# A change to a kernel

A Trainium2 kernel in raw Bass. Each change is traced through the code before it is run; then its result is given, and at the end why.

## The inputs

From the reference program:

~~~python
kernel_name = 'mk_seq_postln_d1_jaxref_r8_0a2040'
~~~

The reference program's inputs, by name, type and shape:

~~~text
L0_attn_x: float32 [8, 512, 128]
L0_attn_wq: float32 [128, 128]
L0_attn_w_down: float32 [128, 64]
L0_attn_wk_up: float32 [64, 128]
L0_attn_wv_up: float32 [64, 128]
L0_attn_wo: float32 [128, 128]
L0_ffn_norm_weight: float32 [128]
L0_ffn_router_w: float32 [8, 128]
L0_ffn_sw1: float32 [128, 512]
L0_ffn_sb1: float32 [512]
L0_ffn_sw2: float32 [512, 128]
L0_ffn_sb2: float32 [128]
L0_ffn_ew1: float32 [8, 128, 512]
L0_ffn_eb1: float32 [8, 512]
L0_ffn_ew2: float32 [8, 512, 128]
L0_ffn_eb2: float32 [8, 128]
~~~

## The kernel

This version passes the check below. Parts that the changes do not touch are left out, as marked.

~~~python
from contextlib import ExitStack
import numpy as np
import concourse.bass as bass
from concourse import mybir
F32 = mybir.dt.float32
BF16 = mybir.dt.bfloat16
F32R = mybir.dt.float32r
U32 = mybir.dt.uint32
ACT = mybir.ActivationFunctionType
ALU = mybir.AluOpType
AXIS_X = mybir.AxisListType.X
P = 128
N_HEAD = 16
PAGE = 32
ROPE_THETA = 10000.0
TOPK = 2
LN_EPS = 1e-5
RMS_EPS = 1e-8
TOPK_EPS = 1e-6
HALF = 64
PARTS = 3
TERMS = [(0, 0), (0, 1), (0, 2), (1, 0), (1, 1), (2, 0)]
MASK_BIG = -1.0e38
class Engine:
    def __init__(self, engine):
        self.engine, self.past = engine, {}
    def wait_ge(self, sem, value):
        if value > self.past.get(sem.name, 0):
            self.past[sem.name] = value
            self.engine.wait_ge(sem, value)
def due(starts, step, offset=0):
    return [b for b, first in starts.items() if first + offset == step]
def build(nc, x, xT_in, wq2, w_downT, wkv_up, wo, norm_weight, router_wT, sw1, sw2, sb2, b1T_in,
          ew1, ew2, eb2, rope_cos, rope_sin, stack_rows, identb_in, ident_in,
          before_in, prior_in, region_in, thresholds_in, upto_in, tile_index_in, token_in, out):
    B, T, E = x.shape
    L = w_downT.shape[0]
    D = E // N_HEAD
    NE, _, H = ew1.shape
    assert E == P and D == 8 and T == 512
    QT = T // P
    NT = B * QT
    HT = H // P
    NP = N_HEAD // 2
    GH = 4
    NG = N_HEAD // GH
    PPB = P // PAGE
    N_MASK = QT * (PPB - 1)
    ROWS_CONST = PARTS + N_MASK
    ROW_TERM = PARTS
    ROW_MASK = ROW_TERM + D * len(TERMS)
    DEPTH = ROW_MASK + N_MASK
    assert DEPTH <= HALF
    SCALE = 1.0 / float(np.sqrt(D))
    VW = 32
    PAIR = 2 * D
    SLOTS = 10
    LAG = 34
    NSTACK = 3
    FT = 2 * P
    ROWS = NT * P + FT
    N_TILES = NT * P * TOPK // FT + NE - 1
    MAX_E_TILES = NT * P // FT
    NPROB = 12
    N_SHARED = NT // 2
    ROW_W = E + 4
    GROUPS = B * NG
    PER_B = NG * SLOTS
    PER_H = PER_B // 2
    STEPS = GROUPS * SLOTS + LAG + 10
    PROJECT = {b: PER_B * b - 63 for b in range(B)}
    LOADS = {b: PER_B * b - 36 for b in range(B)}
    MAXIMA = {(b, half): PER_B * b + PER_H * (half + 1) for b in range(B) for half in range(2)}
    VALUES = {b: PER_B * b + 12 for b in range(B)}
    FINISH = {b: PER_B * (b + 2) for b in range(B)}
    SPLIT = {f: STEPS - 6 + 2 * f for f in range(NE + 1)}
    SHARED = {m: STEPS + 7 * m for m in range(N_SHARED)}
    PLAIN, COS, SWAPPED, SIN = (0, 12), (2, 14), (2, 15), (4, 17)
    ROPE, HIGH, REST1, MID, LOW, STORE = (5, 18), (8, 20), (10, 22), (11, 23), (12, 24), (14, 26)
    HEADS, SHARES_OF, ATTN_T, ATTN_T_OUT = (4, 6), (6, 8), 14, 16
    WO, ADD, STATS, AGGR, NORM, XN = 27, 29, (30, 32), 33, 34, 45
    XN_T, XN_T_OUT, XN_LO, ROUTER, GATE, TOKEN = 49, 51, 53, 64, 65, 43
    ABOVE, TIES, CHOOSE, RANK, PICK, SHARES, AHEAD, ROWS_OF, SCATTER = 75, 76, 77, 79, 81, 82, 83, 84, 85
    PLAN = FINISH[B - 1] + SCATTER
    LAST = SHARED[N_SHARED - 1] + 6
    spare = {}
    for step in range(PROJECT[0], LAST):
# ... lines 88 to 112 left out
    for step in range(PROJECT[0], LAST):
# ... lines 114 to 126 left out
    with ctx:
        def sb(name, shape, dt=F32, side="left"):
            return ctx.enter_context(nc.sbuf_tensor(name, shape, dt, side=side))
        def sem(name):
            return ctx.enter_context(nc.semaphore(name))
        psum = ctx.enter_context(nc.psum_tensor("psum", [P, 8, 512], F32))
        EXP_BANKS, MAX_BANKS, PV_BANK, MISC_BANKS = (0, 1, 2), (3, 4), 5, (6, 7)
        x_tok = sb("x_tok", [P, NT, E])
        ident = sb("ident", [P, P])
# ... lines 136 to 143 left out
        token = sb("token", [P, NT])
        pad = sb("pad", [P, FT // P, ROW_W])
        spill = sb("spill", [P, 3, FT // P])
        prior, ones = sb("prior", [P, P], BF16), sb("ones", [P, P], BF16)
# ... lines 148 to 151 left out
        tile_index = sb("tile_index", [P, N_TILES, NE])
        row_of = sb("row_of", [P, TOPK, NT], U32)
        minus_half = sb("minus_half", [P, QT])
        before = sb("before", [P, NE, NE])
        W = H + HT * E
        Q_WORDS = K_WORDS = NP * T // 2
        S_WORDS = Q_WORDS + K_WORDS
        recycled = sb("recycled", [P, max(2 * S_WORDS, (NE + 1) * W)])
        w_sb = recycled[:, 0:(NE + 1) * W].rearrange("p (f w) -> p f w", w=W)
        FIRST_FFNS = S_WORDS // W
        xnT_hi = sb("xnT_hi", [P, NT, P], F32R)
        xnT_lo = sb("xnT_lo", [P, NT, P], F32R)
        outT = sb("outT", [P, 2, T])
        rsum = sb("rsum", [P, 2 * N_HEAD])
        attn = sb("attn", [P, QT, E])
        attnT = sb("attnT", [P, T])
        stats = sb("stats", [P, QT, 6])
        moments = sb("moments", [P, QT, 2])
        rstd = sb("rstd", [P, QT])
        rms = sb("rms", [P, QT])
        xn = [sb(f"xn{i}", [P, QT, ROW_W]) for i in range(2)]
        xnT = sb("xnT", [P, T])
        gate = sb("gate", [P, QT, NE])
        above = sb("above", [P, QT, NE, NE])
        equal = sb("equal", [P, QT, NE, NE])
        rank = sb("rank", [P, QT, NE])
        chosen = sb("chosen", [P, 2 * QT - 1, NE], BF16)
        row_all = sb("row_all", [P, QT, NE])
        picked = sb("picked", [P, 2 * TOPK, QT, NE])
        row_f = sb("row_f", [P, TOPK, QT])
        gsum = sb("gsum", [P, QT])
        share = sb("share", [P, TOPK, QT])
        att = ExitStack()
        def asb(name, shape, dt=F32):
            return att.enter_context(nc.sbuf_tensor(name, shape, dt))
# ... lines 187 to 193 left out
        V_BLOCK = GH * VW + PAIR
# ... lines 195 to 234 left out
        scr_qk = nc.dram_tensor("scr_qk", [B, 2, PARTS, P, T], BF16, kind="Internal").ap()
        xs_dram = nc.dram_tensor("xs_dram", [NE * ROWS + FT, ROW_W], F32, kind="Internal").ap()
        ys_dram = nc.dram_tensor("ys_dram", [TOPK * NT * P + 3 * FT, E], F32, kind="Internal").ap()
        scr_m = nc.dram_tensor("scr_m", [B, 2, PARTS * N_HEAD // 2, T], BF16, kind="Internal").ap()
# ... lines 239 to 254 left out
        s_pv, s_outT = sem("pv"), sem("outT")
        s_norm, s_mom, s_first = (sem(n) for n in ("norm", "mom", "first_k"))
        s_route, s_rows = sem("route"), sem("rows")
        s_scatter = [sem(f"scatter{i}") for i in range(2)]
        s_whi, s_wlo = sem("w_hi"), sem("w_lo")
        s_plan, s_table = sem("plan"), sem("table")
        s_regend, s_pad, s_padtile, s_token = sem("region_end"), sem("pad"), sem("pad_tile"), sem("token")
# ... lines 262 to 270 left out
        pe, act, dve, pool, sp = (Engine(e) for e in (nc.tensor, nc.scalar, nc.vector, nc.gpsimd, nc.sync))
        N_LATE = 16 * 16
        N_ROWS = 16 * 6
        def pool_did(*key):
            return s_pool, pooled[key] + 1
        def spare_bank(key):
            return psum[:, MISC_BANKS[spare[key] % 2], :]
        def full(key):
            return s_full[spare[key] % 2], spare[key] // 2 + 1
        def freed(key):
            return s_free[spare[key] % 2], spare[key] // 2 + 1
        def bank_before(key):
            return s_free[spare[key] % 2], spare[key] // 2
        def load_of(b):
            return 16 * 26 * (b // NSTACK + 1)
        def maxima_of(b, half):
            return 32 * (2 * (b // NSTACK) + half + 1)
        def probs_at(G, s):
            return (G * SLOTS + s) % NPROB
        PV_PIECES = [(0, 0, 2 * P), (0, 2 * P, T), (1, P, 5 * P // 2), (1, 5 * P // 2, T), (3, 3 * P, T), (2, 2 * P, T)]
        def pv_of_slot(G, s):
            return 6 * G + (2 if s < GH else 5 if s < 2 * GH else 6)
        def exp_plan(g, s):
            if s < GH:
                return [(g * GH + (s ^ 1), 0, 0)]
            if s < 2 * GH:
                return [(g * GH + (s - GH ^ 1), 1, 0), (g * GH + (s - GH ^ 1), 3, 3 * P)]
            return [(g * GH + (2 * GH + 1 - s) + 2 * i, 2, 2 * P * i) for i in range(2)]
        def max_plan(g, s):
            if s < GH:
                return [(g * GH + s, 3, 0)]
            if s < 2 * GH:
                return [(g * GH + s - GH, 2, 0), (g * GH + s - GH, 0, 3 * P)]
            return [(g * GH + (s - 2 * GH) + 2 * i, 1, 2 * P * i) for i in range(2)]
        def scores_at(step):
            return (*divmod(step - LAG, SLOTS), *divmod(step, SLOTS))
        pair_of = lambda m: slice(2 * m, 2 * m + 2)
        rows_of = lambda dram, first: dram[bass.ds(first, FT), :].rearrange("(j p) e -> p j e", p=P)
        def after_attention(engine):
            engine.wait_ge(*full(("rank", B - 1)))
            engine.wait_ge(*freed(("router", B - 1)))
            engine.wait_ge(s_rows, B)
            engine.wait_ge(*pool_did("xn_lo", B - 1))
            engine.wait_ge(s_outT, GROUPS // 2)
        def sync_program():
            dma = nc.sync.dma_start
            def load_xT(b):
                dma(xT[b % NSTACK][:, :], xT_in[b]).then_inc(s_xT[b % NSTACK], 16)
            def place_rows(i):
                bf = lambda s, first, n: (stack_rows[s, first:first + n, :].bitcast(BF16).unsqueeze(1)
                                          .broadcast_to([n, NP, T]))
                for hp in range(2):
                    r = HALF * hp
                    dma(k_stack[i][r:r + PARTS, :, :], bf(1, 0, PARTS)).then_inc(s_rows_in[i], 16)
                    dma(k_stack[i][r + ROW_MASK:r + DEPTH, :, :], bf(1, PARTS, N_MASK)).then_inc(s_rows_in[i], 16)
                    dma(q_stack[i][r + ROW_MASK:r + DEPTH, :, :], bf(0, PARTS, N_MASK)).then_inc(s_rows_in[i], 16)
# ... lines 327 to 342 left out
            def load_weights(ffns):
                for f in ffns:
                    w1, w2 = (sw1, sw2) if f == 0 else (ew1[f - 1], ew2[f - 1])
                    dma(w_sb[:, f, 0:H], w1).then_inc(s_weights, 16)
                    dma(w_sb[:, f, H:W].rearrange("p (t o) -> p t o", o=E),
                        w2.rearrange("(t p) o -> p t o", p=P)).then_inc(s_weights, 16)
# ... lines 349 to 357 left out
            for step in range(PROJECT[0], LAST):
# ... lines 359 to 373 left out
                for b in due(VALUES, step, 2):
                    if b + NSTACK < B:
                        sp.wait_ge(*full(("values", b)))
                        load_xT(b + NSTACK)
                if step == LOADS[0] + 1:
                    place_rows(1)
                    load_xT(2)
                if step == PER_H + 5:
                    dma(ident[:, :], ident_in).then_inc(s_late, 16)
                    for dst, src in ((wo_sb[:, :], wo), (nw_col[:, :], norm_weight.rearrange("(p a) -> p a", a=1)),
                                     (rwT_raw[:, :], router_wT), (b1T[:, :], b1T_in),
                                     (b2_rows[:, 0, :],
                                      sb2.rearrange("(a n) -> a n", a=1).broadcast_to([P, E])),
                                     (b2_rows[:, 1:, :], eb2.unsqueeze(0).broadcast_to([P, NE, E])),
                                     (token[:, :], token_in), (before[:, :, :], before_in),
                                     (prior[:, :], prior_in.bitcast(BF16)), (region[:, :], region_in),
                                     (thresholds[:, :, :], thresholds_in), (upto[:, :, :], upto_in),
                                     (tile_index[:, :, :], tile_index_in)):
# ... lines 392 to 398 left out
                if step == LAG + PER_B * (B - 2):
                    sp.wait_ge(s_exp_full, PER_B * (B - 2))
                    load_weights(range(FIRST_FFNS))
                    load_weights(range(2 * FIRST_FFNS, NE + 1))
                if step == LAG + PER_B * (B - 1):
                    sp.wait_ge(s_exp_full, PER_B * (B - 1))
                    load_weights(range(FIRST_FFNS, 2 * FIRST_FFNS))
            sp.wait_ge(s_padtile, 1)
            dma(rows_of(xs_dram, NE * ROWS), pad[:, :, :]).then_inc(s_pad, 16)
            sp.wait_ge(s_regend, 1)
            for e_ in range(NE):
                first = nc.sync.value_load(region_end[0:1, e_:e_ + 1], min_val=0, max_val=NE * ROWS - FT)
                dma(rows_of(xs_dram, first), pad[:, :, :]).then_inc(s_pad, 16)
            after_attention(sp)
            for u in range(N_TILES):
                sp.wait_ge(s_table, 1)
                row = nc.sync.value_load(table[0:1, 1, u:u + 1], min_val=0, max_val=NE * ROWS)
                sp.wait_ge(s_pad, 16 * (NE + 1))
                for i in range(2):
                    sp.wait_ge(s_scatter[i], 16 * TOPK * QT * (B // 2))
                sp.wait_ge(s_turn, u - 2)
                sp.wait_ge(s_meta, 5 * (u - 2))
                dma(x_in[u % 3][:, :, :], rows_of(xs_dram, row)).then_inc(s_xs[u % 3], 16)
            for r in range(3):
                sp.wait_ge(s_ys[r], 16 * 2 * len(range(r, N_TILES, 3)))
            sp.wait_ge(s_o, N_SHARED + N_TILES)
            sp.wait_ge(s_w2, N_TILES)
            sp.wait_ge(s_wlo, NE + 1)
            for b in range(B):
                for k in range(TOPK):
# ... lines 429 to 436 left out
        def tensor_program():
# ... lines 438 to 488 left out
            def hidden(n, w, xh, xl):
                for i in range(2):
                    bank = psum[:, (2 * n + i) % 4, :]
                    pe.wait_ge(s_g, 2 * (n - 2) + i + 1)
                    for c in range(2):
                        at = slice((2 * i + c) * P, (2 * i + c + 1) * P)
                        dst = bank[:, c * FT:(c + 1) * FT]
                        mm(dst, w[:, 0, at], xh, start=True, stop=False)
                        mm(dst, w[:, 0, at], xl, start=False, stop=False)
                        ins = mm(dst, w[:, 1, at], xh, start=False, stop=True)
                    ins.then_inc(s_hid, 1)
            def project_out(n, w2):
                bank = psum[:, 4 + n % 2, :]
                pe.wait_ge(s_g, 2 * n + 2)
                pe.wait_ge(s_y, n - 1)
                for j in range(2):
                    for t4 in range(HT):
                        ins = mm(bank[:, j * P:(j + 1) * P], g_f[n % 2][:, t4, j * P:(j + 1) * P], w2[:, t4, :],
                                 start=(t4 == 0), stop=(t4 == HT - 1))
                ins.then_inc(s_o, 1)
            for step in range(PROJECT[0], LAST):
# ... lines 510 to 573 left out
                for b in due(FINISH, step, WO):
                    key = ("wo", b)
                    pe.wait_ge(*bank_before(key))
                    pe.wait_ge(*freed(("attnT", b)))
                    for j in range(QT):
                        ins = mm(spare_bank(key)[:, j * P:(j + 1) * P], attnT[:, j * P:(j + 1) * P],
                                 wo_sb[:, :], start=True, stop=True)
                    ins.then_inc(full(key)[0], 1)
                for b in due(FINISH, step, XN_T):
                    key = ("xnT", b)
                    pe.wait_ge(*bank_before(key))
                    pe.wait_ge(*pool_did("xn", b))
                    for j in range(QT):
                        ins = turn(spare_bank(key)[:, j * P:(j + 1) * P], xn[b % 2][:, j, 0:E], ident[:, :])
                    ins.then_inc(full(key)[0], 1)
                for b in due(FINISH, step, ROUTER):
                    key = ("router", b)
                    pe.wait_ge(*bank_before(key))
                    pe.wait_ge(s_setup, 1)
                    pe.wait_ge(*freed(("xnT", b)))
                    for j in range(QT):
                        ins = mm(spare_bank(key)[:, j * NE:(j + 1) * NE], xnT[:, j * P:(j + 1) * P],
                                 rwT[:, :], start=True, stop=True)
                    ins.then_inc(full(key)[0], 1)
                for b in due(FINISH, step, RANK):
                    key = ("rank", b)
# ... lines 600 to 635 left out
        def scalar_program():
            activate = nc.scalar.activation
            def relu(n, bias):
                for t4 in range(HT):
                    k, c = divmod(t4, 2)
                    act.wait_ge(s_hid, 2 * n + k + 1)
                    act.wait_ge(s_o, n - 1)
                    ins = activate(g_f[n % 2][:, t4, :], psum[:, (2 * n + k) % 4, c * FT:(c + 1) * FT],
                                   ACT.Relu, bias=bias(t4))
                    if c == 1:
                        ins.then_inc(s_g, 1)
            for step in range(PROJECT[0], LAST):
# ... lines 648 to 683 left out
                for b in due(FINISH, step, ATTN_T_OUT):
                    act.wait_ge(*full(("attnT", b)))
                    if b >= 1:
                        act.wait_ge(*full(("wo", b - 1)))
                    activate(attnT[:, :], spare_bank(("attnT", b)), ACT.Copy).then_inc(freed(("attnT", b))[0], 1)
                for b in due(FINISH, step, XN_T_OUT):
                    act.wait_ge(*full(("xnT", b)))
                    if b >= 1:
                        act.wait_ge(*pool_did("xn_lo", b - 1))
                    activate(xnT[:, :], spare_bank(("xnT", b)), ACT.Copy)
                    activate(xnT_hi[:, b * QT:(b + 1) * QT, :].rearrange("p q t -> p (q t)"),
                             spare_bank(("xnT", b)), ACT.Copy).then_inc(freed(("xnT", b))[0], 1)
                for b in due(FINISH, step, TOKEN):
                    act.wait_ge(s_late, N_LATE)
                    act.wait_ge(s_scatter[b % 2], 16 * TOPK * QT * (b // 2))
                    activate(xn[b % 2][:, :, E + 1], token[:, b * QT:(b + 1) * QT], ACT.Copy).then_inc(s_token, 1)
                for b in due(FINISH, step, GATE):
                    act.wait_ge(*full(("router", b)))
                    activate(gate[:, :, :].rearrange("p q n -> p (q n)"),
                             spare_bank(("router", b))[:, 0:QT * NE], ACT.Exp, scale=-1.0
                             ).then_inc(freed(("router", b))[0], 1)
                for f in due(SPLIT, step):
                    act.wait_ge(s_weights, 16 * 2 * (NE + 1))
# ... lines 707 to 710 left out
                    for s_ in range(2):
                        act.wait_ge(s_store[s_], 16 * B)
                    activate(w1_split[:, f, 0, :], w_sb[:, f, 0:H], ACT.Copy, scale=nw_col[:, 0:1]).then_inc(s_whi, 1)
                for m in due(SHARED, step, 1):
                    relu(m, lambda t4: b1T[:, t4:t4 + 1])
# ... lines 716 to 731 left out
        def vector_program():
# ... lines 733 to 766 left out
            for step in range(PROJECT[0], LAST):
# ... lines 768 to 826 left out
                if step == PROJECT[0] + ROPE[1]:
                    dve.wait_ge(*freed(("plain", 0, 1)))
                    dve.wait_ge(*freed(("swapped", 0, 1)))
                    v.tensor_tensor(turned[1][:, :], turned[1][:, :], raw[1][:, :], ALU.add).then_inc(s_first, 1)
                if step == PROJECT[0] + REST1[1]:
                    dve.wait_ge(s_high, 2)
                    v.tensor_tensor(raw[1][:, :], turned[1][:, :], parts[1][:, 0, :], ALU.subtract).then_inc(s_first, 1)
                    dve.wait_ge(s_first, 2)
                    v.tensor_copy(parts[1][:, 1, :], raw[1][:, :]).then_inc(s_first, 1)
                    dve.wait_ge(s_first, 3)
                    v.tensor_tensor(parts[1][:, 2, :], raw[1][:, :], parts[1][:, 1, :], ALU.subtract
                                    ).then_inc(s_first, 1)
                for c in range(2):
                    for b in due(FINISH, step, SHARES_OF[c]):
                        key = ("heads", b, c)
                        heads = spare_bank(key).rearrange("p (h c) -> p h c", c=PAIR)
                        dve.wait_ge(*full(key))
                        if c or b:
                            dve.wait_ge(*freed(("heads", b, 0) if c else ("heads", b - 1, 1)))
                        v.reciprocal(rsum[:, :], heads[:, :, D]).then_inc(s_norm, 1)
                        dve.wait_ge(s_norm, 2 * b + c + 1)
                        if b:
                            dve.wait_ge(*full(("attnT", b - 1)))
                        v.tensor_tensor(attn[:, 2 * c:2 * c + 2, :].rearrange("p j (h d) -> p (j h) d", d=D),
                                        heads[:, :, 0:D], rsum[:, :].unsqueeze(2).broadcast_to([P, 2 * N_HEAD, D]),
                                        ALU.mult).then_inc(freed(key)[0], 1)
                for b in due(FINISH, step, ADD):
                    rows = x_tok[:, b * QT:(b + 1) * QT, :]
                    dve.wait_ge(*full(("wo", b)))
                    v.tensor_tensor(rows, spare_bank(("wo", b)).rearrange("p (q e) -> p q e", q=QT), rows, ALU.add
                                    ).then_inc(freed(("wo", b))[0], 1)
                for k in range(2):
                    for b in due(FINISH, step, STATS[k]):
                        dve.wait_ge(*freed(("wo", b)))
                        if b:
                            dve.wait_ge(*pool_did("norm", b - 1, 5 + QT))
                        for j in (2 * k, 2 * k + 1):
                            v.bn_stats(stats[:, j, :], x_tok[:, b * QT + j, :]).then_inc(s_mom, 1)
                for b in due(FINISH, step, AGGR):
                    dve.wait_ge(s_mom, 2 * QT * b + QT)
                    for j in range(QT):
                        v.bn_aggr(moments[:, j, :], stats[:, j, :]).then_inc(s_mom, 1)
                for b in due(FINISH, step, ABOVE):
                    mine = gate[:, :, :].unsqueeze(3).broadcast_to([P, QT, NE, NE])
                    other = gate[:, :, :].unsqueeze(2).broadcast_to([P, QT, NE, NE])
                    dve.wait_ge(*freed(("router", b)))
                    v.tensor_scalar(gate[:, :, :], gate[:, :, :], 1.0, None, ALU.add).then_inc(s_route, 1)
                    dve.wait_ge(s_route, 19 * b + 1)
                    v.reciprocal(gate[:, :, :], gate[:, :, :]).then_inc(s_route, 1)
                    dve.wait_ge(s_route, 19 * b + 2)
                    v.tensor_tensor(above[:, :, :, :], other, mine, ALU.is_gt).then_inc(s_route, 1)
                    v.tensor_tensor(equal[:, :, :, :], other, mine, ALU.is_equal).then_inc(s_route, 1)
                for b in due(FINISH, step, TIES):
                    earlier = before[:, :, :].unsqueeze(1).broadcast_to([P, QT, NE, NE])
                    dve.wait_ge(s_route, 19 * b + 4)
                    v.tensor_tensor(equal[:, :, :, :], equal[:, :, :, :], earlier, ALU.mult).then_inc(s_route, 1)
                    dve.wait_ge(s_route, 19 * b + 5)
                    v.tensor_tensor(above[:, :, :, :], above[:, :, :, :], equal[:, :, :, :], ALU.add
                                    ).then_inc(s_route, 1)
                for b in due(FINISH, step, CHOOSE):
                    dve.wait_ge(s_route, 19 * b + 6)
                    v.tensor_reduce(rank[:, :, :], above[:, :, :, :], AXIS_X, ALU.add).then_inc(s_route, 1)
                    dve.wait_ge(s_route, 19 * b + 7)
                    v.tensor_scalar(chosen[:, QT - 1:, :], rank[:, :, :], float(TOPK), None, ALU.is_lt
                                    ).then_inc(s_route, 1)
                for b in due(FINISH, step, PICK):
                    tiles = slice(b * QT, (b + 1) * QT)
                    dve.wait_ge(s_route, 19 * b + 7)
                    for k in range(TOPK):
                        v.scalar_tensor_tensor(out=picked[:, k, :, :], in0=rank[:, :, :], scalar=float(k),
                                               in1=gate[:, :, :], op0=ALU.is_equal, op1=ALU.mult
                                               ).then_inc(s_route, 1)
                    dve.wait_ge(s_route, 19 * b + 10)
                    v.tensor_reduce(share[:, :, :], picked[:, 0:TOPK, :, :], AXIS_X, ALU.add
                                    ).then_inc(s_route, 1)
                for b in due(FINISH, step, SHARES):
                    dve.wait_ge(s_route, 19 * b + 11)
                    v.tensor_tensor(gsum[:, :], share[:, 0, :], share[:, 1, :], ALU.add).then_inc(s_route, 1)
                    dve.wait_ge(s_route, 19 * b + 12)
                    v.tensor_scalar(gsum[:, :], gsum[:, :], TOPK_EPS, None, ALU.add).then_inc(s_route, 1)
                    dve.wait_ge(s_route, 19 * b + 13)
                    v.reciprocal(gsum[:, :], gsum[:, :]).then_inc(s_route, 1)
                    dve.wait_ge(s_route, 19 * b + 14)
                    v.tensor_tensor(share[:, :, :], share[:, :, :],
                                    gsum[:, :].unsqueeze(1).broadcast_to([P, TOPK, QT]), ALU.mult
                                    ).then_inc(s_route, 1)
                for b in due(FINISH, step, AHEAD):
                    bank = spare_bank(("rank", b))
                    ahead = bank[:, 0:QT * NE].rearrange("p (q n) -> p q n", n=NE)
                    dve.wait_ge(*full(("rank", b)))
                    dve.wait_ge(s_setup, 1)
                    if b:
                        dve.wait_ge(*freed(("rank", b - 1)))
                    v.tensor_tensor(row_all[:, :, :], ahead, filled[:, :].unsqueeze(1).broadcast_to([P, QT, NE]),
                                    ALU.add).then_inc(s_route, 1)
                    dve.wait_ge(s_route, 19 * b + 16)
                    v.tensor_tensor(filled[:, :], bank[:, P:P + NE], filled[:, :], ALU.add
                                    ).then_inc(freed(("rank", b))[0], 1)
                for b in due(FINISH, step, ROWS_OF):
                    tiles = slice(b * QT, (b + 1) * QT)
                    dve.wait_ge(s_route, 19 * b + 16)
                    for k in range(TOPK):
                        v.scalar_tensor_tensor(out=picked[:, TOPK + k, :, :], in0=rank[:, :, :], scalar=float(k),
                                               in1=row_all[:, :, :], op0=ALU.is_equal, op1=ALU.mult
                                               ).then_inc(s_route, 1)
                    dve.wait_ge(s_route, 19 * b + 18)
                    v.tensor_reduce(row_f[:, :, :], picked[:, TOPK:, :, :], AXIS_X, ALU.add).then_inc(s_route, 1)
                    dve.wait_ge(s_route, 19 * b + 19)
                    v.tensor_copy(row_of[:, :, tiles], row_f[:, :, :])
                    v.tensor_copy(xn[b % 2][:, :, E], row_f[:, 0, :])
                    v.tensor_copy(xn[b % 2][:, :, E + 2], share[:, 0, :])
                    v.tensor_tensor(xn[b % 2][:, :, E + 3], share[:, 1, :], share[:, 0, :], ALU.subtract
                                    ).then_inc(s_rows, 1)
                for f in due(SPLIT, step, 1):
                    dve.wait_ge(s_whi, f + 1)
# ... lines 942 to 944 left out
                for m in due(SHARED, step, 4):
                    dve.wait_ge(s_o, m + 1)
                    dve.wait_ge(*pool_did("xn", m // 2))
                    v.tensor_tensor(x_tok[:, pair_of(m), :],
                                    psum[:, 4 + m % 2, 0:FT].rearrange("p (j e) -> p j e", j=2),
                                    x_tok[:, pair_of(m), :], ALU.add).then_inc(s_y, 1)
                if step == PLAN:
                    plan_tiles()
# ... lines 953 to 1029 left out
        def gpsimd_program():
# ... lines 1031 to 1038 left out
            for step in range(PROJECT[0], LAST):
# ... lines 1040 to 1065 left out
                for b in due(FINISH, step, NORM):
# ... lines 1067 to 1074 left out
                    for j in range(QT):
                        pool.wait_ge(s_pool, pooled["norm", b, 2 + j])
                        g.tensor_scalar(x_tok[:, b * QT + j, :], x_tok[:, b * QT + j, :], moments[:, j, 0:1],
                                        rstd[:, j:j + 1], ALU.subtract, ALU.mult).then_inc(s_pool, 1)
                    pool.wait_ge(s_pool, pooled["norm", b, 2 + QT])
                    g.tensor_tensor(rms[:, :], rstd[:, :], rstd[:, :], ALU.mult).then_inc(s_pool, 1)
                    pool.wait_ge(s_pool, pooled["norm", b, 3 + QT])
                    g.tensor_tensor(rms[:, :], rms[:, :], var, ALU.mult).then_inc(s_pool, 1)
                    pool.wait_ge(s_pool, pooled["norm", b, 4 + QT])
                    g.tensor_scalar(rms[:, :], rms[:, :], RMS_EPS, None, ALU.add).then_inc(s_pool, 1)
                    pool.wait_ge(s_pool, pooled["norm", b, 5 + QT])
                    g.tensor_tensor(rms[:, :], rms[:, :], minus_half[:, :], ALU.pow).then_inc(s_pool, 1)
                for b in due(FINISH, step, XN):
                    pool.wait_ge(s_pool, pooled["xn", b])
                    pool.wait_ge(s_scatter[b % 2], 16 * TOPK * QT * (b // 2))
                    g.tensor_tensor(xn[b % 2][:, :, 0:E], x_tok[:, b * QT:(b + 1) * QT, :],
                                    rms[:, :].unsqueeze(2).broadcast_to([P, QT, E]), ALU.mult).then_inc(s_pool, 1)
                for b in due(FINISH, step, XN_LO):
                    flat = lambda a: a[:, b * QT:(b + 1) * QT, :].rearrange("p q t -> p (q t)")
                    pool.wait_ge(s_pool, pooled["xn_lo", b])
                    pool.wait_ge(*freed(("xnT", b)))
                    g.tensor_tensor(flat(xnT_lo), xnT[:, :], flat(xnT_hi).bitcast(F32), ALU.subtract
                                    ).then_inc(s_pool, 1)
                for n in range(TOPK * QT):
                    for b in due(FINISH, step, SCATTER + 2 * n):
                        j, k = divmod(n, TOPK)
                        pool.wait_ge(s_rows, b + 1)
                        pool.wait_ge(s_token, b + 1)
                        g.indirect_dma_start(
                            xs_dram, bass.IndirectOffsetOnAxis(row_of[:, k, b * QT + j:b * QT + j + 1], 0),
                            xn[b % 2][:, j, :], None).then_inc(s_scatter[b % 2], 16)
            for u in range(N_TILES):
                pool.wait_ge(s_ready, u + 1)
                pool.wait_ge(s_meta, 5 * u + 5)
                for j in range(2):
                    g.indirect_dma_start(ys_dram, bass.IndirectOffsetOnAxis(y_row[u % 3][:, j:j + 1], 0),
                                         y_out[u % 3][:, j, :], None).then_inc(s_ys[u % 3], 16)
                if u < B:
                    pool.wait_ge(s_pool, len(pooled))
                    pool.wait_ge(s_bias, u)
                    pool.wait_ge(s_y, N_SHARED)
                    g.tensor_tensor(x_tok[:, u * QT:(u + 1) * QT, :], x_tok[:, u * QT:(u + 1) * QT, :],
                                    b2_rows[:, 0:1, :].broadcast_to([P, QT, E]), ALU.add).then_inc(s_bias, 1)
            for b in range(B):
                of_b = slice(b * QT, (b + 1) * QT)
# ... lines 1120 to 1130 left out
_INS = ["L0_attn_x", "L0_attn_xT", "L0_attn_wq2", "L0_attn_w_downT", "L0_attn_wkv_up", "L0_attn_wo",
        "L0_ffn_norm_weight", "L0_ffn_router_wT", "L0_ffn_sw1", "L0_ffn_sw2", "L0_ffn_sb2", "L0_ffn_b1T",
        "L0_ffn_ew1", "L0_ffn_ew2", "L0_ffn_eb2"]
def columns(E):
    pair, half, d = np.meshgrid(np.arange(N_HEAD // 2), np.arange(2), np.arange(E // N_HEAD), indexing="ij")
    return (pair * 2 * (E // N_HEAD) + half * (E // N_HEAD) + d).transpose(1, 2, 0).ravel()
def laid_out(inputs):
    x, wq, wk, wo = (inputs[f"L0_attn_{n}"] for n in ("x", "wq", "wk_up", "wo"))
    E = x.shape[2]
# ... lines 1140 to 1151 left out
def shape_constants(T, E, n_expert, n_token):
    D = E // N_HEAD
# ... lines 1154 to 1159 left out
    rope_cos = np.ascontiguousarray(cos[:, pair].T)
    rope_sin = np.ascontiguousarray((sin[:, pair] * sign).T)
# ... lines 1162 to 1169 left out
    stack_rows = bf16(np.stack([np.concatenate([np.zeros((PARTS, T)), mask_q]),
                                np.concatenate([-np.ones((PARTS, T)), mask_k])]))
    e = np.arange(n_expert)
    n_rows = n_token + 2 * P
    wide = lambda a: np.ascontiguousarray(np.broadcast_to(a.astype(np.float32), (P,) + a.shape))
    prior = bf16(np.triu(np.ones((P, P)), 1))
    n_tiles = n_token * TOPK // (2 * P) + n_expert - 1
    thresholds = np.broadcast_to(2 * P * np.arange(n_token // (2 * P)), (n_expert, n_token // (2 * P)))
    tile_index = np.broadcast_to(np.arange(n_tiles)[:, None], (n_tiles, n_expert))
    return [rope_cos, rope_sin, stack_rows, bf16(np.eye(P)), np.eye(P, dtype=np.float32), wide(e[None, :] < e[:, None]),
            prior, wide(e * n_rows), wide(thresholds), wide(e[None, :] <= e[:, None]), wide(tile_index),
            np.arange(n_token, dtype=np.float32).reshape(-1, P).T]
def kernel(**inputs):
    import numpy as _np
    import concourse.bacc as _bacc
    from concourse import mybir as _mybir
    from concourse.bass_utils import run_bass_kernel_spmd as _run
    nc = _bacc.Bacc("TRN2", target_bir_lowering=False, num_devices=1)
    arrays, args = {}, []
    def give(name, a):
        a = _np.ascontiguousarray(a)
        arrays[name] = a
        args.append(nc.dram_tensor(name, a.shape, _mybir.dt.from_np(a.dtype), kind="ExternalInput").ap())
    given = laid_out(inputs)
    for name in _INS:
        give(f"in_{name}", given[name])
    B, T, E = inputs["L0_attn_x"].shape
    for i, a in enumerate(shape_constants(T, E, inputs["L0_ffn_ew1"].shape[0], B * T)):
        give(f"const_{i}", a)
    args.append(nc.dram_tensor("out", (B, T, E), F32, kind="ExternalOutput").ap())
    build(nc, *args)
    r = _run(nc, [arrays], core_ids=[0])
    return r.results[0]["out"]
~~~

## The check

Each version is built for the chip and then run in the instruction-level simulator with its race detector on. The run must end, and the outputs must be finite and agree with the reference within bounds. A version can fail by a data race, a semaphore race, a deadlock, NaN or inf, wrong values, a read of memory that it has not written, or a refusal by the build. The simulator fills memory that was never written with NaN and refuses most reads of bytes that still belong to an earlier tile.

## Change 1, to the kernel above

~~~diff
--- before.py
+++ after.py
@@ -29,7 +29,8 @@
             self.past[sem.name] = value
             self.engine.wait_ge(sem, value)
 def due(starts, step, offset=0):
-    return [b for b, first in starts.items() if first + offset == step]
+    of = lambda b: offset if isinstance(offset, int) else offset[max(0, b + 3 - len(starts))]
+    return [b for b, first in starts.items() if first + of(b) == step]
 def build(nc, x, xT_in, wq2, w_downT, wkv_up, wo, norm_weight, router_wT, sw1, sw2, sb2, b1T_in,
           ew1, ew2, eb2, rope_cos, rope_sin, stack_rows, identb_in, ident_in,
           before_in, prior_in, region_in, thresholds_in, upto_in, tile_index_in, token_in, out):
@@ -69,19 +70,25 @@
     PER_H = PER_B // 2
     STEPS = GROUPS * SLOTS + LAG + 10
     PROJECT = {b: PER_B * b - 63 for b in range(B)}
-    LOADS = {b: PER_B * b - 36 for b in range(B)}
+    LOADS = {b: PER_B * b - 32 for b in range(B)}
     MAXIMA = {(b, half): PER_B * b + PER_H * (half + 1) for b in range(B) for half in range(2)}
     VALUES = {b: PER_B * b + 12 for b in range(B)}
     FINISH = {b: PER_B * (b + 2) for b in range(B)}
     SPLIT = {f: STEPS - 6 + 2 * f for f in range(NE + 1)}
     SHARED = {m: STEPS + 7 * m for m in range(N_SHARED)}
     PLAIN, COS, SWAPPED, SIN = (0, 12), (2, 14), (2, 15), (4, 17)
-    ROPE, HIGH, REST1, MID, LOW, STORE = (5, 18), (8, 20), (10, 22), (11, 23), (12, 24), (14, 26)
-    HEADS, SHARES_OF, ATTN_T, ATTN_T_OUT = (4, 6), (6, 8), 14, 16
-    WO, ADD, STATS, AGGR, NORM, XN = 27, 29, (30, 32), 33, 34, 45
-    XN_T, XN_T_OUT, XN_LO, ROUTER, GATE, TOKEN = 49, 51, 53, 64, 65, 43
-    ABOVE, TIES, CHOOSE, RANK, PICK, SHARES, AHEAD, ROWS_OF, SCATTER = 75, 76, 77, 79, 81, 82, 83, 84, 85
-    PLAN = FINISH[B - 1] + SCATTER
+    ROPE, HIGH, REST1, MID, LOW, STORE = (5, 19), (8, 23), (10, 25), (11, 26), (12, 27), (14, 29)
+    HEADS, SHARES_OF = ((4, 4, 0), (6, 6, 1)), (8, 8, 2)
+    ATTN_T, ATTN_T_OUT, WO, ADD = (14, 14, 5), (16, 16, 6), (24, 24, 12), (26, 26, 13)
+    STATS, AGGR, NORM, XN = ((27, 27, 14), (28, 28, 14)), (30, 30, 15), (46, 46, 16), (55, 55, 17)
+    XN_T, XN_T_OUT, XN_LO = (66, 66, 40), (68, 68, 41), (98, 71, 43)
+    ROUTER, GATE, TOKEN = (76, 76, 47), (77, 77, 48), (73, 73, 45)
+    SIGMOID, ABOVE, EQUAL = ((83, 78, 49), (84, 78, 49)), (85, 79, 50), (86, 79, 50)
+    TIES, SUM, ORDER, CHOOSE = (87, 80, 51), (89, 80, 51), (90, 81, 52), (91, 81, 52)
+    PICK, SHARES, RANK = ((92, 82, 53), (93, 82, 53)), ((94, 83, 54), (95, 83, 54)), (96, 83, 61)
+    AHEAD, ROWS_OF, ROW, META = (98, 85, 62), ((102, 86, 63), (103, 86, 63)), (104, 87, 64), (105, 87, 64)
+    SCATTER = [(106 + 2 * n, 88 + 2 * n, 65 + 2 * n) for n in range(TOPK * QT)]
+    PLAN = FINISH[B - 1] + META[2] + 1
     LAST = SHARED[N_SHARED - 1] + 6
     spare = {}
     for step in range(PROJECT[0], LAST):
@@ -152,7 +159,7 @@
         tile_index = sb("tile_index", [P, N_TILES, NE])
         row_of = sb("row_of", [P, TOPK, NT], U32)
         minus_half = sb("minus_half", [P, QT])
-        before = sb("before", [P, NE, NE])
+        before = sb("before", [P, NE, NE], BF16)
         W = H + HT * E
         Q_WORDS = K_WORDS = NP * T // 2
         S_WORDS = Q_WORDS + K_WORDS
@@ -162,18 +169,18 @@
         xnT_hi = sb("xnT_hi", [P, NT, P], F32R)
         xnT_lo = sb("xnT_lo", [P, NT, P], F32R)
         outT = sb("outT", [P, 2, T])
-        rsum = sb("rsum", [P, 2 * N_HEAD])
+        rsum = sb("rsum", [P, 2, 2 * N_HEAD])
         attn = sb("attn", [P, QT, E])
         attnT = sb("attnT", [P, T])
         stats = sb("stats", [P, QT, 6])
         moments = sb("moments", [P, QT, 2])
         rstd = sb("rstd", [P, QT])
         rms = sb("rms", [P, QT])
-        xn = [sb(f"xn{i}", [P, QT, ROW_W]) for i in range(2)]
+        xn = [sb(f"xn{i}", [P, QT, ROW_W]) for i in range(3)]
         xnT = sb("xnT", [P, T])
         gate = sb("gate", [P, QT, NE])
-        above = sb("above", [P, QT, NE, NE])
-        equal = sb("equal", [P, QT, NE, NE])
+        above = sb("above", [P, QT, NE, NE], BF16)
+        equal = sb("equal", [P, QT, NE, NE], BF16)
         rank = sb("rank", [P, QT, NE])
         chosen = sb("chosen", [P, 2 * QT - 1, NE], BF16)
         row_all = sb("row_all", [P, QT, NE])
@@ -255,7 +262,7 @@
         s_pv, s_outT = sem("pv"), sem("outT")
         s_norm, s_mom, s_first = (sem(n) for n in ("norm", "mom", "first_k"))
         s_route, s_rows = sem("route"), sem("rows")
-        s_scatter = [sem(f"scatter{i}") for i in range(2)]
+        s_scatter = [sem(f"scatter{i}") for i in range(3)]
         s_whi, s_wlo = sem("w_hi"), sem("w_lo")
         s_plan, s_table = sem("plan"), sem("table")
         s_regend, s_pad, s_padtile, s_token = sem("region_end"), sem("pad"), sem("pad_tile"), sem("token")
@@ -385,7 +392,7 @@
                                      (b2_rows[:, 0, :],
                                       sb2.rearrange("(a n) -> a n", a=1).broadcast_to([P, E])),
                                      (b2_rows[:, 1:, :], eb2.unsqueeze(0).broadcast_to([P, NE, E])),
-                                     (token[:, :], token_in), (before[:, :, :], before_in),
+                                     (token[:, :], token_in), (before[:, :, :], before_in.bitcast(BF16)),
                                      (prior[:, :], prior_in.bitcast(BF16)), (region[:, :], region_in),
                                      (thresholds[:, :, :], thresholds_in), (upto[:, :, :], upto_in),
                                      (tile_index[:, :, :], tile_index_in)):
@@ -414,8 +421,8 @@
                 sp.wait_ge(s_table, 1)
                 row = nc.sync.value_load(table[0:1, 1, u:u + 1], min_val=0, max_val=NE * ROWS)
                 sp.wait_ge(s_pad, 16 * (NE + 1))
-                for i in range(2):
-                    sp.wait_ge(s_scatter[i], 16 * TOPK * QT * (B // 2))
+                for i in range(3):
+                    sp.wait_ge(s_scatter[i], 16 * TOPK * QT * len(range(i, B, 3)))
                 sp.wait_ge(s_turn, u - 2)
                 sp.wait_ge(s_meta, 5 * (u - 2))
                 dma(x_in[u % 3][:, :, :], rows_of(xs_dram, row)).then_inc(s_xs[u % 3], 16)
@@ -584,7 +591,7 @@
                     pe.wait_ge(*bank_before(key))
                     pe.wait_ge(*pool_did("xn", b))
                     for j in range(QT):
-                        ins = turn(spare_bank(key)[:, j * P:(j + 1) * P], xn[b % 2][:, j, 0:E], ident[:, :])
+                        ins = turn(spare_bank(key)[:, j * P:(j + 1) * P], xn[b % 3][:, j, 0:E], ident[:, :])
                     ins.then_inc(full(key)[0], 1)
                 for b in due(FINISH, step, ROUTER):
                     key = ("router", b)
@@ -695,10 +702,12 @@
                              spare_bank(("xnT", b)), ACT.Copy).then_inc(freed(("xnT", b))[0], 1)
                 for b in due(FINISH, step, TOKEN):
                     act.wait_ge(s_late, N_LATE)
-                    act.wait_ge(s_scatter[b % 2], 16 * TOPK * QT * (b // 2))
-                    activate(xn[b % 2][:, :, E + 1], token[:, b * QT:(b + 1) * QT], ACT.Copy).then_inc(s_token, 1)
+                    act.wait_ge(s_scatter[b % 3], 16 * TOPK * QT * (b // 3))
+                    activate(xn[b % 3][:, :, E + 1], token[:, b * QT:(b + 1) * QT], ACT.Copy).then_inc(s_token, 1)
                 for b in due(FINISH, step, GATE):
                     act.wait_ge(*full(("router", b)))
+                    if b:
+                        act.wait_ge(s_route, 19 * (b - 1) + 10)
                     activate(gate[:, :, :].rearrange("p q n -> p (q n)"),
                              spare_bank(("router", b))[:, 0:QT * NE], ACT.Exp, scale=-1.0
                              ).then_inc(freed(("router", b))[0], 1)
@@ -836,20 +845,22 @@
                     dve.wait_ge(s_first, 3)
                     v.tensor_tensor(parts[1][:, 2, :], raw[1][:, :], parts[1][:, 1, :], ALU.subtract
                                     ).then_inc(s_first, 1)
-                for c in range(2):
-                    for b in due(FINISH, step, SHARES_OF[c]):
-                        key = ("heads", b, c)
-                        heads = spare_bank(key).rearrange("p (h c) -> p h c", c=PAIR)
-                        dve.wait_ge(*full(key))
-                        if c or b:
-                            dve.wait_ge(*freed(("heads", b, 0) if c else ("heads", b - 1, 1)))
-                        v.reciprocal(rsum[:, :], heads[:, :, D]).then_inc(s_norm, 1)
-                        dve.wait_ge(s_norm, 2 * b + c + 1)
-                        if b:
-                            dve.wait_ge(*full(("attnT", b - 1)))
+                for b in due(FINISH, step, SHARES_OF):
+                    both = psum[:, MISC_BANKS[0]:MISC_BANKS[1] + 1, :].rearrange("p i (h c) -> p i h c", c=PAIR)
+                    for c in range(2):
+                        dve.wait_ge(*full(("heads", b, c)))
+                    if b:
+                        dve.wait_ge(*freed(("heads", b - 1, 1)))
+                    v.reciprocal(rsum[:, :, :], both[:, :, :, D]).then_inc(s_norm, 1)
+                    dve.wait_ge(s_norm, b + 1)
+                    if b:
+                        dve.wait_ge(*full(("attnT", b - 1)))
+                    for c in range(2):
+                        i = spare["heads", b, c] % 2
                         v.tensor_tensor(attn[:, 2 * c:2 * c + 2, :].rearrange("p j (h d) -> p (j h) d", d=D),
-                                        heads[:, :, 0:D], rsum[:, :].unsqueeze(2).broadcast_to([P, 2 * N_HEAD, D]),
-                                        ALU.mult).then_inc(freed(key)[0], 1)
+                                        both[:, i, :, 0:D],
+                                        rsum[:, i, :].unsqueeze(2).broadcast_to([P, 2 * N_HEAD, D]),
+                                        ALU.mult).then_inc(freed(("heads", b, c))[0], 1)
                 for b in due(FINISH, step, ADD):
                     rows = x_tok[:, b * QT:(b + 1) * QT, :]
                     dve.wait_ge(*full(("wo", b)))
@@ -866,42 +877,48 @@
                     dve.wait_ge(s_mom, 2 * QT * b + QT)
                     for j in range(QT):
                         v.bn_aggr(moments[:, j, :], stats[:, j, :]).then_inc(s_mom, 1)
-                for b in due(FINISH, step, ABOVE):
-                    mine = gate[:, :, :].unsqueeze(3).broadcast_to([P, QT, NE, NE])
-                    other = gate[:, :, :].unsqueeze(2).broadcast_to([P, QT, NE, NE])
+                of_pairs = lambda a, axis: a.unsqueeze(axis).broadcast_to([P, QT, NE, NE])
+                mine, other = of_pairs(gate[:, :, :], 3), of_pairs(gate[:, :, :], 2)
+                for b in due(FINISH, step, SIGMOID[0]):
                     dve.wait_ge(*freed(("router", b)))
                     v.tensor_scalar(gate[:, :, :], gate[:, :, :], 1.0, None, ALU.add).then_inc(s_route, 1)
+                for b in due(FINISH, step, SIGMOID[1]):
                     dve.wait_ge(s_route, 19 * b + 1)
                     v.reciprocal(gate[:, :, :], gate[:, :, :]).then_inc(s_route, 1)
+                for b in due(FINISH, step, ABOVE):
                     dve.wait_ge(s_route, 19 * b + 2)
                     v.tensor_tensor(above[:, :, :, :], other, mine, ALU.is_gt).then_inc(s_route, 1)
+                for b in due(FINISH, step, EQUAL):
+                    dve.wait_ge(s_route, 19 * b + 2)
                     v.tensor_tensor(equal[:, :, :, :], other, mine, ALU.is_equal).then_inc(s_route, 1)
                 for b in due(FINISH, step, TIES):
                     earlier = before[:, :, :].unsqueeze(1).broadcast_to([P, QT, NE, NE])
                     dve.wait_ge(s_route, 19 * b + 4)
                     v.tensor_tensor(equal[:, :, :, :], equal[:, :, :, :], earlier, ALU.mult).then_inc(s_route, 1)
+                for b in due(FINISH, step, SUM):
                     dve.wait_ge(s_route, 19 * b + 5)
                     v.tensor_tensor(above[:, :, :, :], above[:, :, :, :], equal[:, :, :, :], ALU.add
                                     ).then_inc(s_route, 1)
-                for b in due(FINISH, step, CHOOSE):
+                for b in due(FINISH, step, ORDER):
                     dve.wait_ge(s_route, 19 * b + 6)
                     v.tensor_reduce(rank[:, :, :], above[:, :, :, :], AXIS_X, ALU.add).then_inc(s_route, 1)
+                for b in due(FINISH, step, CHOOSE):
                     dve.wait_ge(s_route, 19 * b + 7)
                     v.tensor_scalar(chosen[:, QT - 1:, :], rank[:, :, :], float(TOPK), None, ALU.is_lt
                                     ).then_inc(s_route, 1)
-                for b in due(FINISH, step, PICK):
-                    tiles = slice(b * QT, (b + 1) * QT)
-                    dve.wait_ge(s_route, 19 * b + 7)
-                    for k in range(TOPK):
+                for k in range(TOPK):
+                    for b in due(FINISH, step, PICK[k]):
+                        dve.wait_ge(s_route, 19 * b + 7)
                         v.scalar_tensor_tensor(out=picked[:, k, :, :], in0=rank[:, :, :], scalar=float(k),
                                                in1=gate[:, :, :], op0=ALU.is_equal, op1=ALU.mult
                                                ).then_inc(s_route, 1)
+                for b in due(FINISH, step, SHARES[0]):
                     dve.wait_ge(s_route, 19 * b + 10)
                     v.tensor_reduce(share[:, :, :], picked[:, 0:TOPK, :, :], AXIS_X, ALU.add
                                     ).then_inc(s_route, 1)
-                for b in due(FINISH, step, SHARES):
                     dve.wait_ge(s_route, 19 * b + 11)
                     v.tensor_tensor(gsum[:, :], share[:, 0, :], share[:, 1, :], ALU.add).then_inc(s_route, 1)
+                for b in due(FINISH, step, SHARES[1]):
                     dve.wait_ge(s_route, 19 * b + 12)
                     v.tensor_scalar(gsum[:, :], gsum[:, :], TOPK_EPS, None, ALU.add).then_inc(s_route, 1)
                     dve.wait_ge(s_route, 19 * b + 13)
@@ -922,20 +939,21 @@
                     dve.wait_ge(s_route, 19 * b + 16)
                     v.tensor_tensor(filled[:, :], bank[:, P:P + NE], filled[:, :], ALU.add
                                     ).then_inc(freed(("rank", b))[0], 1)
-                for b in due(FINISH, step, ROWS_OF):
-                    tiles = slice(b * QT, (b + 1) * QT)
-                    dve.wait_ge(s_route, 19 * b + 16)
-                    for k in range(TOPK):
+                for k in range(TOPK):
+                    for b in due(FINISH, step, ROWS_OF[k]):
+                        dve.wait_ge(s_route, 19 * b + 16)
                         v.scalar_tensor_tensor(out=picked[:, TOPK + k, :, :], in0=rank[:, :, :], scalar=float(k),
                                                in1=row_all[:, :, :], op0=ALU.is_equal, op1=ALU.mult
                                                ).then_inc(s_route, 1)
+                for b in due(FINISH, step, ROW):
                     dve.wait_ge(s_route, 19 * b + 18)
                     v.tensor_reduce(row_f[:, :, :], picked[:, TOPK:, :, :], AXIS_X, ALU.add).then_inc(s_route, 1)
+                for b in due(FINISH, step, META):
                     dve.wait_ge(s_route, 19 * b + 19)
-                    v.tensor_copy(row_of[:, :, tiles], row_f[:, :, :])
-                    v.tensor_copy(xn[b % 2][:, :, E], row_f[:, 0, :])
-                    v.tensor_copy(xn[b % 2][:, :, E + 2], share[:, 0, :])
-                    v.tensor_tensor(xn[b % 2][:, :, E + 3], share[:, 1, :], share[:, 0, :], ALU.subtract
+                    v.tensor_copy(row_of[:, :, b * QT:(b + 1) * QT], row_f[:, :, :])
+                    v.tensor_copy(xn[b % 3][:, :, E], row_f[:, 0, :])
+                    v.tensor_copy(xn[b % 3][:, :, E + 2], share[:, 0, :])
+                    v.tensor_tensor(xn[b % 3][:, :, E + 3], share[:, 1, :], share[:, 0, :], ALU.subtract
                                     ).then_inc(s_rows, 1)
                 for f in due(SPLIT, step, 1):
                     dve.wait_ge(s_whi, f + 1)
@@ -1086,8 +1104,8 @@
                     g.tensor_tensor(rms[:, :], rms[:, :], minus_half[:, :], ALU.pow).then_inc(s_pool, 1)
                 for b in due(FINISH, step, XN):
                     pool.wait_ge(s_pool, pooled["xn", b])
-                    pool.wait_ge(s_scatter[b % 2], 16 * TOPK * QT * (b // 2))
-                    g.tensor_tensor(xn[b % 2][:, :, 0:E], x_tok[:, b * QT:(b + 1) * QT, :],
+                    pool.wait_ge(s_scatter[b % 3], 16 * TOPK * QT * (b // 3))
+                    g.tensor_tensor(xn[b % 3][:, :, 0:E], x_tok[:, b * QT:(b + 1) * QT, :],
                                     rms[:, :].unsqueeze(2).broadcast_to([P, QT, E]), ALU.mult).then_inc(s_pool, 1)
                 for b in due(FINISH, step, XN_LO):
                     flat = lambda a: a[:, b * QT:(b + 1) * QT, :].rearrange("p q t -> p (q t)")
@@ -1096,13 +1114,13 @@
                     g.tensor_tensor(flat(xnT_lo), xnT[:, :], flat(xnT_hi).bitcast(F32), ALU.subtract
                                     ).then_inc(s_pool, 1)
                 for n in range(TOPK * QT):
-                    for b in due(FINISH, step, SCATTER + 2 * n):
+                    for b in due(FINISH, step, SCATTER[n]):
                         j, k = divmod(n, TOPK)
                         pool.wait_ge(s_rows, b + 1)
                         pool.wait_ge(s_token, b + 1)
                         g.indirect_dma_start(
                             xs_dram, bass.IndirectOffsetOnAxis(row_of[:, k, b * QT + j:b * QT + j + 1], 0),
-                            xn[b % 2][:, j, :], None).then_inc(s_scatter[b % 2], 16)
+                            xn[b % 3][:, j, :], None).then_inc(s_scatter[b % 3], 16)
             for u in range(N_TILES):
                 pool.wait_ge(s_ready, u + 1)
                 pool.wait_ge(s_meta, 5 * u + 5)
@@ -1176,7 +1194,7 @@
     n_tiles = n_token * TOPK // (2 * P) + n_expert - 1
     thresholds = np.broadcast_to(2 * P * np.arange(n_token // (2 * P)), (n_expert, n_token // (2 * P)))
     tile_index = np.broadcast_to(np.arange(n_tiles)[:, None], (n_tiles, n_expert))
-    return [rope_cos, rope_sin, stack_rows, bf16(np.eye(P)), np.eye(P, dtype=np.float32), wide(e[None, :] < e[:, None]),
+    return [rope_cos, rope_sin, stack_rows, bf16(np.eye(P)), np.eye(P, dtype=np.float32), bf16(wide(e[None, :] < e[:, None])),
             prior, wide(e * n_rows), wide(thresholds), wide(e[None, :] <= e[:, None]), wide(tile_index),
             np.arange(n_token, dtype=np.float32).reshape(-1, P).T]
 def kernel(**inputs):
~~~

### Trace

1. The diff in order.
 - `due`: an offset may be a tuple, indexed by `max(0, b+3-len(starts))`.
 - Constants: LOADS, the second K positions, all FINISH offsets, SCATTER, PLAN.
 - `before`, `above`, `equal` become BF16; `rsum` is [P,2,32]; three `xn` and three `s_scatter`.
 - SP: `before_in.bitcast(BF16)` and new final scatter counts.
 - PE: transpose source `xn[b % 3]`.
 - ACT: TOKEN with modulo 3; GATE with a new wait on `s_route`.
 - DVE: one reciprocal over PSUM banks 6 and 7; routing split over more steps; META writes `xn[b % 3]`.
 - Pool: XN and the scatters with modulo 3. Host: `bf16(wide(...))`.

2. `due`. FINISH has B keys, so b ≤ B-3 takes entry 0, B-2 entry 1, B-1 entry 2. Integer offsets (PROJECT, SPLIT, SHARED, the tuple-keyed MAXIMA) take the first arm and never index. PER_B = 4*10 = 40, and FINISH[b] = 40(b+2). The old last scatter was at 40B+139 and the loop ends before LAST = 40B+44+7(2B-1)+6, so the passing code had B ≥ 7. The new last scatter is at 40B+40+79 = 40B+119, inside the loop.

3. Does any batch's routing overtake another on DVE? `s_route` counts assume batch order. Batch b ≤ B-3 runs 83 to 105; its successor begins at 123, or at 118 for B-2. B-2 ends at 87, and B-1 begins at 49+40 = 89 on the same base. No overlap. Increments per batch: SIGMOID 1, 2; ABOVE 3; EQUAL 4; TIES 5; SUM 6; ORDER 7; CHOOSE 8; PICK 9, 10; SHARES 11 to 15; AHEAD 16; ROWS_OF 17, 18; ROW 19. Each wait asks for exactly its producer's count. Where two pieces share a step (49, 49, 50, 50, 51, 51) the code order is the count order.

4. Gate overwrite. ACT writes `gate` for b at 77 while PICK of b-1 reads it. The last reader is the second PICK, count 19(b-1)+10, and the new wait names that count. For B-1, GATE is at 88 on the base of B-2 and PICK[1] at 82, so the wait cannot point forwards.

5. Do the heads of one batch really hold different banks for `both`? The banks follow `spare[key] % 2`. The building of `spare` is left out. From the printed offsets modulo 40: heads 4, 6; VALUES begins at 12; attnT 14; rank 16; plain 17, 29; swapped 19, 32; wo 24; xnT 26; router 36. Nothing printed lies between 4 and 6. For B-1 heads are at 0 and 1, the previous router at -4, attnT at 5. The two keys are consecutive, hence banks 6 and 7. DVE waits `full` of both before the reciprocal, and the banks are freed only by the later multiplies. `rsum[:, i]` and `both[:, i]` use the same bank index, so halves match even when c=0 sits in bank 7.

6. Removed waits there: `freed(heads b,0)` before the second reciprocal is not needed, because each half has its own `rsum` slot. Across batches the wait on `freed(heads b-1, 1)` remains, and `full(attnT b-1)` still protects `attn`. `s_norm` now rises once per batch and is awaited at b+1. The shape [P,2,32] agrees on both sides, with one PSUM input; the Trainium skill says trn2 allows one instruction to read several PSUM banks.

7. Deadlock around two misc banks. Each key needs the key two before it freed. Steady: attnT 14 against heads or values freed from 8 on; plain 17 against attnT freed 16; swapped 19 against rank freed 18; plain 29 against wo freed 26; swapped 32 against xnT freed 28; router 36 against plain freed 31. Tail on the base of B-1: heads 0/1 freed 2, attnT 5/6, wo 12/13, rank(B-3) 16/18, xnT(B-2) 26/28, router 36/37, xnT(B-1) 40/41, rank(B-2) 43/45, router(B-1) 47/48, rank(B-1) 61/62. Every need points to an earlier step. The outT and PV positions for HEADS at 0 are left out and cannot be judged.

8. `xn` with three slots. Each batch adds 8*16 = 128 to `s_scatter[b % 3]`. Batch 3 waits 128 on slot 0, batch 7 waits 256 on slot 1, after batches 1 and 4. XN and TOKEN both wait. Does META lack a wait for columns E, E+2 and E+3? It follows route ← router ← xnT ← pool XN of b, which waited for scatter b-3, so the chain closes it. PE's read of `xn` for b-3 precedes its scatter through rank and `s_rows`. SP waits `len(range(i, B, 3))` batches per slot, the exact total.

9. `xnT` is rewritten by ACT at 68+40 = 108; XN_LO of b is at 98, and the wait is kept. The router's read is covered because ACT already passed `full(router b)` at 77. For B-1: 81 on the base of B-2, against XN_LO 71 and GATE 77.

10. `chosen` is rewritten at 131 after DVE waited `full(rank b)` at 98; tail 92 against 85. `rms`: NORM of B-1 at 56 follows XN of B-2 at 55 on Pool, and the Pool waits count all earlier ops. `moments` and `stats` are held by the wait on `norm b-1`. STATS of B-1 is at 54, NORM of B-2 at 46.

11. Values. `above` and `equal` hold 0 or 1, and their sum is at most 1, exact in bf16; the reduce goes to F32 `rank`. `before` takes the `bf16` and `bitcast` route that `prior` and the three-dimensional `stack_rows` take. The body of `bf16` is left out. Both ends of `before` changed together.

12. K path. STORE ends at 40b-34 and LOADS is at 40b-32, so SP's wait follows the store; first use is at step 40b. ROPE 19 follows SIN 17, HIGH 23, REST1 25. PLAN is 40B+105, after META at 40B+104. SHARED m=14 at 40B+142 follows the last XN_LO at 40B+83 (B=8).

13. Space: a third `xn` adds 4*132*4 = 2112 bytes and `rsum` 128, less the bf16 savings. The total cannot be formed.

14. No printed line breaks. The riskiest new access is the reciprocal over banks 6 and 7, closed by waiting `full` for both heads keys, consecutive on the printed offsets. Residual risk lies in the hidden `spare`/`pooled` loops and the space. The forecast is a pass.

Verdict before the run: it passes the check (chance of passing: 80 in 100).

### Result

The version passed the check. It also gave the right result on a Trainium2 chip.

## Why change 1 passed

A near version failed with a data race:

~~~text
RaceCondition: Single-core race (core 0)
WRITE(gate) without proper synchronization with prior op READ(gate) which is DVE instruction #711, but this WRITE is only synchronized with DVE instructions through #709.
Prior Instruction I-9871 : DVE TensorScalarPtr out=[dt.float32@picked_set+32:[[128, 128], [1, 32]]] in=[dt.float32@rank_set:[[32, 128], [1, 32]], 1, dt.float32@gate_set:[[32, 128], [1, 32]]] op0=AluOpType.is_equal reverse0=False op1=AluOpType.mult reverse1=False apply_transpose=False is_tensor_scalar_addr=False is_scalar_tensor_tensor=True is_tensor_tensor_scan=False negate_second_output=False  update:S[route]++1
[cut]
~~~

From that version to this one:

~~~diff
--- before.py
+++ after.py
@@ -707,4 +707,6 @@
                 for b in due(FINISH, step, GATE):
                     act.wait_ge(*full(("router", b)))
+                    if b:
+                        act.wait_ge(s_route, 19 * (b - 1) + 10)
                     activate(gate[:, :, :].rearrange("p q n -> p (q n)"),
                              spare_bank(("router", b))[:, 0:QT * NE], ACT.Exp, scale=-1.0
~~~

The easiest place to break is `gate`, one buffer for all batches. ACT's Exp for batch b overwrites it while DVE's PICK of batch b-1 may still read it. The rule comes from the message: the write must be synchronized with that read. The added `act.wait_ge(s_route, 19 * (b - 1) + 10)` does this, since 10 is the count after the second PICK.

The near version lacks only that wait. Its message names the `is_equal`/`mult` read of `gate`, DVE #711, with ordering only through #709. The output at `picked_set+32` fits k=1. #709 is likely CHOOSE, reached through PE's RANK, whose wait is left out.

The pair is likely batches B-2 and B-1. On B-2's base, the printed offsets give xnT(B-1) 80, PICK(B-2) 82, rank(B-2) 83, router(B-1) 87 and GATE(B-1) 88. `bank_before` for that router reaches two keys back, to xnT(B-1), which ACT frees. It does not reach `freed(("rank", b))`, which DVE signals after PICK.

In the kernel before the change the same keys ran rank(B-2) 79, xnT(B-1) 89, router(B-1) 104. There `bank_before` did mean the release of rank(B-2), issued after PICK at 81. The new offsets lost that indirect cover, and the explicit wait replaces it.

The trace in hindsight. The forecast was right. Step 4 decided it: it named the second PICK as last reader of `gate`, matched it to count 10, and placed B-1's GATE at 88 against PICK at 82. Step 14 ranked the reciprocal over two banks as the riskiest access; the near run points to `gate`, and step 4 had not noticed that the old cover through the rank bank was gone. Steps 5, 7, 11 and 13 rested on left-out lines: the `spare` order, the outT and PV positions, the body of `bf16`, and the space total. The pass settles that the build fits and that this schedule ends with right values.

To carry over. When a change moves offsets in a schedule whose PSUM banks are handed out in turn, recompute which earlier key each bank wait reaches, because a single shared buffer such as `gate` may have been protected only through that wait.
